# A change to a kernel

A Trainium2 kernel in raw Bass. Each change is traced through the code before it is run; then its result is given, and at the end why.

## The inputs

From the reference program:

~~~python
kernel_name = 'mk_flamingo_gated_d2_seqx_r8_10b4d6'
~~~

The reference program's inputs, by name, type and shape:

~~~text
x: float32 [4, 256, 256]
ctx_1024: float32 [4, 1601, 128]
mask_BxS2_bf1: bool [4, 1601]
g_xattn: float32 [2]
g_ffn: float32 [2]
L0_xattn_Wq: float32 [256, 256]
L0_xattn_bq: float32 [256]
L0_xattn_Wk: float32 [128, 256]
L0_xattn_bk: float32 [256]
L0_xattn_Wv: float32 [128, 256]
L0_xattn_bv: float32 [256]
L0_xattn_Wkv_dca: float32 [128, 512]
L0_xattn_bkv_dca: float32 [512]
L0_xattn_qn_w: float32 [16]
L0_xattn_qn_b: float32 [16]
L0_xattn_kn_w: float32 [16]
L0_xattn_kn_b: float32 [16]
L0_xattn_kn_dca_w: float32 [16]
L0_xattn_kn_dca_b: float32 [16]
L0_xattn_Wo: float32 [256, 256]
L0_xattn_bo: float32 [256]
L0_ffn_sw1: float32 [128, 256]
L0_ffn_swg: float32 [128, 256]
L0_ffn_sw2: float32 [256, 128]
L0_ffn_rw1: float32 [16, 128, 64]
L0_ffn_rwg: float32 [16, 128, 64]
L0_ffn_rw2: float32 [16, 64, 128]
L0_ffn_Wg: float32 [16, 256]
L0_ffn_Wdown: float32 [64, 256]
L0_ffn_Wup: float32 [256, 64]
L0_ffn_biases: float32 [16]
L1_xattn_Wq: float32 [256, 2048]
L1_xattn_Wk: float32 [128, 1024]
L1_xattn_Wv: float32 [128, 1024]
L1_xattn_Wo: float32 [2048, 256]
L1_ffn_W_up: float32 [1024, 256]
L1_ffn_W_gate: float32 [1024, 256]
L1_ffn_W_down: float32 [256, 1024]
~~~

## The kernel

This version passes the check below. Parts that the changes do not touch are left out, as marked.

~~~python
from contextlib import ExitStack
import concourse.bass as bass
from concourse import mybir
F32 = mybir.dt.float32
BF16 = mybir.dt.bfloat16
U8 = mybir.dt.uint8
I32 = mybir.dt.int32
ALU = mybir.AluOpType
ACT = mybir.ActivationFunctionType
AX = mybir.AxisListType
B, S, D, KD = 4, 256, 256, 128
S2, NDCA = 1601, 16
NMAIN = S2 - NDCA
NKT = 13
TAIL = S2 - 12 * 128
TMAIN = NMAIN - 12 * 128
H = 16
NT = B * S // 128
E = 16
NG = B * 8
SCALE1 = 1.0 / float(128.0 ** 0.5)
NEG = 1e30
HALF = 801
INS = ["x", "ctxT", "ctxk", "mrow", "mcol", "mtail", "gates", "wk0", "wv0", "wo0", "bo0", "prm",
# ... lines 25 to 28 left out
NF = 3
STEPPED = ((1, 0), (1, 1), (1, 2))
def part(gen, n):
    for _ in range(n):
        next(gen)
        yield
def chain(*gens):
    for g in gens:
        if g is not None:
            yield from g
class Plan:
    def __init__(self):
        self.slot, self.fills = {}, [0] * 8
        self.norms, self.rowed, self.turns = [], set(), 0
        self.main, self.ffn = [], []
        self.stage0()
        self.stage1()
        self.stage2()
        self.stage3()
    def fill(self, bank, *piece):
        self.slot[piece] = (bank, self.fills[bank])
        self.fills[bank] += 1
# ... lines 51 to 70 left out
        ring, known, rowed = [0], set(), set()
        def piece(*p, bank=None):
            if bank is not None:
                self.fill(bank, *p)
            to.append(p)
        def first_batch(bank, qs):
            def keys(kt):
                piece("kv", 0, kt, bank=bank())
            def turned(hf, c):
                piece("kt", 0, hf, c, bank=bank())
            def slots(hf):
                for p in range(4 * hf, 4 * hf + 4):
                    if p % 2 == 0:
                        piece("qr", 0, p, bank=bank())
                        yield
                    for c in range(4):
                        piece("kr", 0, p, c, bank=bank())
                        if c == 3:
                            known.add((0, p))
                        yield
                    if hf and p < 7:
                        piece("lr", 0, p - 3)
# ... lines 93 to 172 left out
            def bank():
                ring[0] += 1
                return banks[(ring[0] - 1) % len(banks)]
            def queries():
                yield from self.norm(to, 0, b)
                for t in range(2):
                    piece("q", b, t, bank=bank())
                    yield
# ... lines 181 to 248 left out
        def finish(g):
            piece("oA", g)
            yield
            piece("oB", g, bank=7)
            yield
            if g % 4 == 3:
                piece("oC", g // 4, bank=7)
                yield
                piece("oD", g // 4, bank=7)
                yield
                yield from self.norm(to, 1, g // 4)
        mxs = chain(*[maxima(g) for g in range(16)])
        og, paced = iter(()), [0]
        def early():
            for _ in range(3):
                yield
            piece("w1ld")
            for _ in range(4):
                yield
            piece("wold")
            yield
            piece("sel")
            yield
            yield from routed(to, 0, 3)
# ... lines 273 to 293 left out
        def pace(half):
            while paced[0] * 26 < (2 * (s + LEAD0) + half) * 29:
                next(mxs, None)
                paced[0] += 1
# ... lines 298 to 344 left out
    def stage1(self):
        to = self.main
        def piece(*p, bank=None):
            if bank is not None:
                self.fill(bank, *p)
            to.append(p)
        def fold():
            for h in range(H):
                piece("fold", h, bank=7)
                yield
# ... lines 355 to 377 left out
        def tail(ch, banks):
            for i in range(4):
                piece("tl", ch, i, bank=banks[i])
                yield
        ends = chain(self.last, self.routed(to, 1, 7))
        work = chain(fold(), context())
        def values():
            for q in range(3):
                piece("vc", 0, q)
                yield
        first, self.second = self.maxima(0), self.maxima(1)
        ahead = chain(self.qproj(0, 7), part(first, 10), self.qproj(1, 7), first, values(), part(self.second, EARLY1))
        for s in range(2 * E + 2):
            if s < 2 * E:
                for k in (1, 0, 2):
                    self.fill(3 * (s % 2) + k, "up", s, k)
                piece("up", s)
            next(ends, None)
# ... lines 396 to 420 left out
    def qproj(self, g, bank=4):
        self.fill(bank, "qp", g)
        self.main.append(("qp", g))
        yield
        yield
        self.main.append(("ql", g))
        yield
    def turn(self, g, first):
        self.turns += g > 0
        return 4 + self.turns % 3 if g else first
    def maxima(self, g):
        for k in range(9):
            if k < 8:
                self.fill(self.turn(g, 4), "md", g, k // 2, k % 2)
                self.main.append(("md", g, k // 2, k % 2))
                yield
            if k:
                self.fill(self.turn(g, 5), "mb", g, (k - 1) // 2, (k - 1) % 2)
                self.main.append(("mb", g, (k - 1) // 2, (k - 1) % 2))
                yield
        self.main.append(("mf", g))
        yield
        yield
        yield
        self.fill(7, "m1n", g)
        self.main.append(("m1n", g))
        yield
        self.rowed.add(g)
        self.main.append(("m1r", g))
        yield
    def stage2(self):
        to = self.main
        rowed = self.rowed
        ntile = [0]
        def piece(*p, bank=None):
            if bank is not None:
                self.fill(bank, *p)
            to.append(p)
        def masked(b):
            assert b < 2 or ("m1n", 8 * (b - 1) - 1) in self.slot
            assert ("m1n", 8 * b) not in self.slot
            for k in range(7):
                piece("mk", b, k)
                yield
        def context(b):
            piece("cxl", b)
            yield
            yield
            for kind in ("cx", "cz", "cy"):
                for half in range(2):
                    piece(kind, b, half)
                    yield
        def values(b):
            piece("vl", b)
            yield
            for q in range(3):
                piece("vc", b, q)
                yield
            yield
# ... lines 480 to 495 left out
        def finish(g):
# ... lines 497 to 500 left out
            if last:
                piece("xh", 0)
                self.fill(4, "o1p", B - 1, 0)
                piece("o1h", 0)
            piece("o1b", g, bank=7)
            yield
            if last:
                self.fill(5, "o1p", B - 1, 1)
                piece("o1h", 1)
            piece("o1c", g)
# ... lines 511 to 516 left out
        def later(tile):
            while now[0] < tile:
                yield
# ... lines 520 to 525 left out
        def pace(half):
            while paced[0] * 26 < (2 * (s + LEAD1) + half) * 24:
                next(mgs, None)
                paced[0] += 1
# ... lines 530 to 558 left out
        def piece(*p, bank=None):
            if bank is not None:
                self.fill(bank, *p)
            to.append(p)
        def halves(ch):
            piece("xh", ch)
            yield
        def project(ch, banks):
            for i in range(4):
                piece("pj", ch, i, bank=banks[i])
                yield
# ... lines 570 to 587 left out
    def __init__(self, eng):
        self.eng, self.passed = eng, {}
    def wait_ge(self, sem, value):
        if self.passed.get(id(sem), 0) < value:
            self.passed[id(sem)] = value
            self.eng.wait_ge(sem, value)
class Count:
    def __init__(self, sem):
        self.sem, self.n = sem, 0
    def up(self, by=1):
        self.n += by
        return by
def program(nc, a, out):
    root = ExitStack()
    with root:
        T, V, A, G, SP = nc.tensor, nc.vector, nc.scalar, nc.gpsimd, nc.sync
        pe, dve, act, pool, sp = Queue(T), Queue(V), Queue(A), Queue(G), Queue(SP)
        plan = Plan()
        slot = plan.slot
        def sem(name):
            return root.enter_context(nc.semaphore(name))
        full = [sem(f"full{i}") for i in range(8)]
        free = [sem(f"free{i}") for i in range(8)]
        def filled(*p):
            i, n = slot[p]
            return full[i], n + 1
        def emptied(*p):
            i, n = slot[p]
            return free[i], n + 1
        pe_chain, dve_chain, act_chain, pool_chain = (Count(sem(n)) for n in ("pe_own", "dve_own", "act_own", "pool_own"))
        arena = root.enter_context(nc.sbuf_tensor("arena", [128, 207 * 256], F32))
        class Region:
            def __init__(self, lo, hi=207 * 1024):
                self.at, self.hi = lo, hi
        keep = Region(0)
        def sb(name, shape, dt=F32, region=keep):
            n = 1
            for v in shape[1:]:
                n *= v
            size = (n * {F32: 4, BF16: 2, U8: 1}[dt] + 63) // 64 * 64
            lo = region.at
            region.at += size
            assert region.at <= region.hi, (name, region.at, region.hi)
            t_ = arena[0:shape[0], lo // 4:(lo + size) // 4]
            if dt != F32:
                t_ = t_.bitcast(dt)
            t_ = t_[:, 0:n]
            if len(shape) > 2:
                ax = "abcde"[:len(shape) - 1]
                t_ = t_.rearrange(f"p ({' '.join(ax)}) -> p {' '.join(ax)}", **dict(zip(ax, shape[1:])))
            return t_
        def mm(out_, lhsT, rhs, start=True, stop=True):
            return T.matmul(out_, lhsT, rhs, start=start, stop=stop, skip_group_check=True)
        BK = [root.enter_context(nc.psum_tensor(f"BK{i}", [128, 512], F32)) for i in range(8)]
        x_sb = sb("x_sb", [128, NT, D])
        idn = sb("idn", [128, 128])
# ... lines 644 to 654 left out
        KB = 1024
# ... lines 656 to 676 left out
        Q = sb("Q", [128, 2, 8, 256], BF16, L0b)
# ... lines 678 to 737 left out
        M1h, M1l = (sb(f"M1{i}", [128, 2, H, 128], BF16, Region(p0_at + 8 * KB * i, p0_at + 8 * KB * (i + 1))) for i in range(2))
        CTa, CTb = Region(base, va1_at), Region(va1_at, p0_at)
        ctl = sb("ctl", [128, B, S2], BF16, CTa)
        dch = [sb(f"dch{b}", [128, S2 - 256], BF16, CTa) for b in range(B)]
        cth = sb("cth", [128, B, S2], BF16, CTb)
        MK = Region(kst1_at, q_end - 16 * KB)
        mb8 = sb("mb8", [128, S2], U8, MK)
# ... lines 745 to 748 left out
        qh = sb("qh", [128, 3, 512], BF16, MK)
        ql = sb("ql", [128, 3, 512], BF16, MK)
        rl = sb("rl", [128, 3, 512], BF16, MK)
        CK, L1 = Region(81 * KB, kst1_at), Region(q_end)
        SM = Region(p0_at + 16 * KB, 81 * KB)
        ckh = sb("ckh", [128, B, NKT, 128], BF16, CK)
        ckl = sb("ckl", [128, B, NKT, 128], BF16, CK)
        junk = sb("junk", [128, 512], BF16, CTa)
        P1 = [sb(f"P1_{i}", [128, 512], F32, CK) for i in range(NR)]
        mcb = sb("mcb", [128, B, NKT], F32, CK)
        mc8 = sb("mc8", [128, B, 12], U8, CK)
        mt8 = sb("mt8", [128, B], U8, CK)
        mp1 = sb("mp1", [128, 4, 2], F32, CTb)
        mm1 = sb("mm1", [128, 4], F32, CTb)
        onb = sb("onb", [128, 128], BF16, CTb)
        on1 = sb("on1", [128, 128], F32, CTb)
        ones = sb("ones", [128, 128], F32, CTb)
        dn = sb("dn", [128, 8], F32, CTb)
        mng = sb("mng", [4, 2, 128], BF16, CTb)
        Ph = [sb(f"Ph_{i}", [128, 512], BF16, (L1, CTb)[i == 0]) for i in range(NR)]
        Pl = [sb(f"Pl_{i}", [128, 512], BF16, (L1, SM)[i == 0]) for i in range(NR)]
        ckf = sb("ckf", [128, NKT, 128], F32, L1)
        low_ = arena[:, (L1.at - 6656) // 4:(L1.at - 6656) // 4 + 256].bitcast(BF16)
        mrw = sb("mrw", [128, 2, 512], BF16, SM)
        acc = sb("acc", [128, 2, 512], F32, L1)
        dg = sb("dg", [128, 4, 128], F32, SM)
        rc = sb("rc", [128, 512], F32, L1)
        oN = sb("oN", [128, H, S], F32, L1)
        tw = [sb(f"tw{i}", [128, 2048], BF16, L1) for i in range(3)]
        wr = sb("wr", [128, 2048], F32, L1)
        asum = sb("asum", [128, 3], F32, L1)
        as4 = sb("as4", [128, 4], F32, L1)
        sc = sb("sc", [128, 3], F32, L1)
        hs_ = sb("hs_", [128, 3, 2], F32, L1)
        F1 = Region(base, 107 * KB)
        ctf = [ctf0] + [wr[:, 0:S2]] * 3
        p_at = rwv[:, 0:2048].bitcast(BF16)
# ... lines 786 to 798 left out
        rowd = [nc.dram_tensor(f"rowd{i}", (16, 128), BF16, kind="Internal").ap() for i in range(2)]
# ... lines 800 to 810 left out
        rows = [sem(f"rows{i}") for i in range(2)]
        bounced1 = [sem(f"bounced1{i}") for i in range(2)]
        rows1 = [sem(f"rows1{i}") for i in range(2)]
        stored = sem("stored")
# ... lines 815 to 826 left out
        def slots_read(queue, b, hf_):
            if b == 1:
                queue.wait_ge(*filled("kr", 0, 4 * hf_ + 3, 3))
            elif b:
                queue.wait_ge(slotted[hf_], 384 * (b - 1))
        def scaled(b, r):
            return (scaled_pool, 5 * b - 4 + r) if b else (scaled_dve, r or 5)
        def summed(u):
            return (ss_dve, u + 1) if u < 5 else (ss_pool, u - 4)
        def q_split(b):
            return 11 * b if b else 5
        def k_split(b, hf_, c):
            return 11 * b + 1 + 5 * hf_ + c if b else 6 * hf_ + c
# ... lines 840 to 844 left out
        def split(u):
            on_pool, n = splits[u]
            return (lo_pool if on_pool else lo_dve), n
        def rows_of(kt):
            return (128, 128 * kt) if kt < 12 else (TAIL, 1536)
        def heads(ap):
            return ap.rearrange("p (h d) -> p h d", d=16)
        def norm_buffer(turn):
            return xn if turn else kc[:, 14:16, :]
        def norm_before(turn, b):
            k = plan.norms.index((turn, b))
            return plan.norms[k - 1] if k else None
# ... lines 857 to 869 left out
        def dve_norm_root(turn, b, part):
            sl = slice(2 * b, 2 * b + 2)
            if part == 0:
                dve.wait_ge(stat1, 8 * (turn - 1) + 2 * b + 2)
                V.tensor_scalar(rsq[:, sl], mv[:, sl, 1], 1e-5, None, ALU.add).then_inc(dve_chain.sem, dve_chain.up())
            dve_root_step(rsq[:, sl], rst[:, sl], rtt[:, :], part, root1)
# ... lines 876 to 901 left out
        def act_norm_root(turn, b):
            sl = slice(2 * b, 2 * b + 2)
            act.wait_ge(cst_set, 1)
            act.wait_ge(stat1, 8 * (turn - 1) + 2 * b + 2) if turn else act.wait_ge(stat0, 2 * b + 2)
            A.activation(rsq[:, sl], mv[:, sl, 1], ACT.Sqrt, bias=cst[:, 0:1]).then_inc(root1 if turn else root0, 1)
        def act_norm_copy(turn, b):
            act.wait_ge(*filled("ln", turn, b))
            if turn == 2:
                A.copy(xq[:, :, b, 0, :], BK[7][:, :].rearrange("p (c n) -> p c n", c=2)).then_inc(xq_high, 1)
                return
            A.copy(xnT[:, :, 256 * b:256 * b + 256],
                   BK[7][:, :].rearrange("p (c n) -> p c n", c=2)).then_inc(free[7], 1)
        def dve_norm_low(b):
            dve.wait_ge(*filled("ln", 2, b))
            dve.wait_ge(xq_high, b + 1)
            V.tensor_tensor(xq[:, :, b, 1, :], BK[7][:, :].rearrange("p (c n) -> p c n", c=2), xq[:, :, b, 0, :],
                            ALU.subtract).then_inc(free[7], 1)
        xq_high, m1_staged, m1_split = (sem(n) for n in ("xq_high", "m1_staged", "m1_split"))
        def pe_norm_turn(turn, b):
            buf = norm_buffer(turn)
            i, n = slot["ln", turn, b]
            pe.wait_ge(ld_id, 16)
            pe.wait_ge(free[i], n)
            pe.wait_ge(norm1, 8 * (turn - 1) + 2 * b + 2) if turn else pe.wait_ge(norm0, 2 * b + 2)
            for k in range(2):
                for c in range(2):
                    j = 2 * c + k
                    t = T.transpose(BK[7][:, 128 * j:128 * j + 128], buf[:, k, 128 * c:128 * c + 128], idn[:, :])
            t.then_inc(full[7], 1)
        mask_done, mk_done, mx_ready = (sem(n) for n in ("mask_done", "mk_done", "mx_ready"))
        def mask_temp(b):
            at = wr_at if b else p_at
            return at[:, 0:S2], at[:, 1632:1632 + S2]
        def dve_mask(b, k):
# ... lines 936 to 952 left out
            elif k == 4:
# ... lines 954 to 956 left out
                dve.wait_ge(dve_chain.sem, dve_chain.n)
                V.tensor_scalar(mst[:, 6:7], mst[:, 5:6], 1.0, None, ALU.max).then_inc(dve_chain.sem, dve_chain.up())
                dve.wait_ge(dve_chain.sem, dve_chain.n)
                V.reciprocal(mst[:, 7:8], mst[:, 6:7]).then_inc(dve_chain.sem, dve_chain.up())
# ... lines 961 to 971 left out
        def pool_mask(b, k):
            if k == 6:
                kept, _ = mask_temp(b)
                pool.wait_ge(mk_done, b + 1)
                if b >= 2:
                    pool.wait_ge(*filled("mb", 8 * (b - 1) - 1, 3, 1))
                for lo, hi in ((0, 401), (401, HALF)):
                    G.tensor_copy(cmb[:, b % 2, lo:hi], kept[:, S2 - HALF + lo:S2 - HALF + hi])
                    t = G.tensor_tensor(cmd[:, b % 2, lo:hi], kept[:, lo:hi], kept[:, S2 - HALF + lo:S2 - HALF + hi],
                                        ALU.subtract)
                t.then_inc(mx_ready, 1)
        rw_split, sel_done, z3_done, wt_zeroed, xl_done, hs_done, pw3_done, r2_done, dn_done, ct_done, ct_high = (
            sem(n) for n in ("rw_split", "sel_done", "z3_done", "wt_zeroed", "xl_done", "hs_done", "pw3_done", "r2_done",
                             "dn_done", "ct_done", "ct_high"))
        ct_step, ct_step_high = sem("ct_step"), sem("ct_step_high")
        ac_done = sem("ac_done")
        mcb_done, q_high, max1_done, p_high, p_low, summed1, pv_done, diag_done, ck_high, ck_low, tern_done = (
            sem(n) for n in ("mcb_done", "q_high", "max1_done", "p_high", "p_low", "summed1", "pv_done",
                             "diag_done", "ck_high", "ck_low", "tern_done"))
        l1_set, t_lt, t_half, dn_recip, pv_taken = (sem(n) for n in ("l1_set", "t_lt", "t_half", "dn_recip", "pv_taken"))
        def prep_over(queue):
            queue.wait_ge(*filled("qr", B - 1, 6))
            queue.wait_ge(*emptied("kt", B - 1, 1, 3))
            queue.wait_ge(*split(11 * B - 2))
            queue.wait_ge(*split(11 * B - 1))
            queue.wait_ge(*scaled(B - 1, 4))
            for hf_ in range(2):
                queue.wait_ge(slotted[hf_], 384 * (B - 1))
        def project1(i, t2, lo, hi):
            for h in range(lo, hi):
                t = mm(BK[i][:, 0:256], oN[:, h, 128 * t2:128 * t2 + 128], N1[:, h, :], start=(h == 0), stop=(h == H - 1))
            return t
        def tensor_main():
            for piece in plan.main:
                kind, arg = piece[0], piece[1:]
                i, n = slot.get(piece, (None, None))
                if n is not None:
                    pe.wait_ge(free[i], n)
                if kind == "ln3":
# ... lines 1011 to 1020 left out
                elif kind == "q":
# ... lines 1022 to 1024 left out
                    pe.wait_ge(wk_centred, 2)
                    mm(BK[i][:, 0:256], xnT[:, 0, tok:tok + 128], wk[:, 2, :], stop=False)
                    mm(BK[i][:, 0:256], xnT[:, 1, tok:tok + 128], wk[:, 3, :], start=False).then_inc(full[i], 1)
                elif kind == "qt":
                    b, = arg
                    pe.wait_ge(*scaled(b, 0))
                    for j in range(4):
                        t = T.transpose(BK[i][:, 128 * j:128 * j + 128],
                                        kc[:, 14 + j % 2, 128 * (j // 2):128 * (j // 2) + 128], idn[:, :])
                    t.then_inc(full[i], 1)
                elif kind == "kt":
# ... lines 1036 to 1038 left out
                    if c < 3:
                        for j in range(4):
                            t = T.transpose(BK[i][:, 128 * j:128 * j + 128], kc[:, 4 * c + j, cs], idn[:, :])
                    else:
                        T.transpose(BK[i][:, 0:TAIL], kc[0:TAIL, 12, cs], idn[0:TAIL, 0:TAIL])
                        t = T.transpose(BK[i][:, 128:128 + TAIL], kc[0:TAIL, 13, cs], idn[0:TAIL, 0:TAIL])
                    t.then_inc(full[i], 1)
                elif kind == "bvt":
                    pe.wait_ge(bv_done, 1)
                    for c in range(2):
                        t = T.transpose(BK[i][:, 128 * c:128 * c + 128], wv[:, 2, 128 * c:128 * c + 128], idn[:, :])
                    t.then_inc(full[i], 1)
                elif kind == "bvo":
                    pe.wait_ge(*emptied("bvt"))
                    pe.wait_ge(ld_wo, 16)
                    mm(BK[i][:, 0:256], ocT[:, 0, 0:128], wo[:, 0, :], stop=False)
                    mm(BK[i][:, 0:256], ocT[:, 1, 0:128], wo[:, 1, :], start=False).then_inc(full[i], 1)
                elif kind == "qr":
                    b, p = arg
# ... lines 1058 to 1065 left out
                elif kind == "kr":
# ... lines 1067 to 1072 left out
                    mm(BK[i][:, 0:m], rsb[:, p % 4, 0, :], kth[p // 4][:, w_], stop=False)
                    mm(BK[i][:, 0:m], rsb[:, p % 4, 1, :], ktl[p // 4][:, w_], start=False).then_inc(full[i], 1)
                elif kind == "mx":
                    g, u, c = arg
# ... lines 1077 to 1096 left out
                elif kind == "mneg":
                    g, = arg
                    pe.wait_ge(max_done, g + 1)
                    T.transpose(BK[i][0:16, 0:128], mmx[:, g % 2, :], idn[:, :]).then_inc(full[i], 1)
                elif kind == "sc":
                    s, = arg
# ... lines 1103 to 1187 left out
                elif kind == "wt":
# ... lines 1189 to 1191 left out
                    for k in range(4):
                        t = T.transpose(BK[i][0:64, 128 * k:128 * k + 128],
                                        pw3[:, 4 * ch + k, :, :].rearrange("p a e -> p (a e)"), idn[:, :])
                    t.then_inc(full[i], 1)
                elif kind == "up":
# ... lines 1197 to 1199 left out
                    for m in (1, 0):
                        i, n = slot["up", s, m]
                        pe.wait_ge(free[i], n)
                        pe.wait_ge(rw_split, 8)
                        mm(BK[i][:, :], rwh[:, m, 128 * e:128 * e + 128], xl[:, ch, :], stop=False)
                        mm(BK[i][:, :], rwl[:, m, 128 * e:128 * e + 128], xl[:, ch, :], start=False).then_inc(full[i], 1)
                    i, n = slot["up", s, 2]
                    pe.wait_ge(free[i], n)
                    pe.wait_ge(sel_done, 1)
# ... lines 1209 to 1221 left out
                elif kind == "tl":
# ... lines 1223 to 1226 left out
                    pe.wait_ge(ld_moe["sw2"], 16)
                    mm(o, hsh[:, ch, 128 * k:128 * k + 128], w2[:, :], stop=False)
                    pe.wait_ge(ac_done, ch + 1)
                    pe.wait_ge(ld_moe["Wu"], 16)
                    mm(o, xlX[:, 128 * k:128 * k + 128], wu_[:, :], start=False).then_inc(full[i], 1)
                elif kind == "qp":
                    g, = arg
                    b = g // 8
                    pe.wait_ge(*emptied("ln", 2, b))
                    pe.wait_ge(m1_split, H)
                    for j in range(2):
                        for dt in range(2):
                            o, high, xh_ = BK[i][:, 256 * j:256 * j + 256], M1h[:, dt, 2 * (g % 8) + j, :], xq[:, dt, b, 0, :]
                            mm(o, high, xh_, start=(dt == 0), stop=False)
                            mm(o, high, xq[:, dt, b, 1, :], start=False, stop=False)
                            t = mm(o, M1l[:, dt, 2 * (g % 8) + j, :], xh_, start=False, stop=(dt == 1))
                    t.then_inc(full[i], 1)
                elif kind in ("md", "mb"):
                    g, u, hf_ = arg
                    lo, hi = ((0, 512), (512, HALF))[hf_]
                    pe.wait_ge(q_high, g + 1)
                    pe.wait_ge(mx_ready, g // 8 + 1)
                    mm(BK[i][:, 0:hi - lo], qh[:, g % 3, 128 * u:128 * u + 128],
                       (cmd if kind == "md" else cmb)[:, g // 8 % 2, lo:hi]).then_inc(full[i], 1)
                elif kind == "m1n":
                    g, = arg
                    pe.wait_ge(max1_done, g + 1)
                    T.transpose(BK[7][0:4, 0:128], mm1[:, :], idn[:, :]).then_inc(full[7], 1)
                elif kind == "s1":
                    s, = arg
                    g, kt = s // NKT, s % NKT
                    b, r, m = g // 8, g % 3, rows_of(kt)[0]
                    ks = slice(128 * kt, 128 * kt + m)
                    high = cth[:, b, ks] if kt < 2 else dch[b][:, 128 * kt - 256:128 * kt - 256 + m]
                    o = BK[i][0:m, :]
                    pe.wait_ge(*emptied("qp", g))
                    if kt < 2:
                        pe.wait_ge(rows1[g % 2], 16 * (g // 2 + 1))
                        pe.wait_ge(l1_set, 4)
                        mm(o, onb[:, 0:m], mrw[:, g % 2, :], stop=False)
                    mm(o, high, qh[:, r, :], start=False, stop=False)
                    mm(o, high, ql[:, r, :], start=False, stop=False)
                    mm(o, ctl[:, b, ks], qh[:, r, :], start=False).then_inc(full[i], 1)
                elif kind == "v1":
                    s, = arg
                    g, kt = s // NKT, s % NKT
                    b, k, m = g // 8, s % NR, rows_of(kt)[0]
                    j = 2 + g % 2
                    pe.wait_ge(p_low, s + 1)
                    pe.wait_ge(ck_low, 3 * b + 3)
                    if kt == 0:
                        pe.wait_ge(pv_taken, g - 1)
                    mm(BK[j][:, :], ckh[0:m, b, kt, :], Ph[k][0:m, :], start=(kt == 0), stop=False)
                    mm(BK[j][:, :], ckl[0:m, b, kt, :], Ph[k][0:m, :], start=False, stop=False)
                    mm(BK[j][:, :], ckh[0:m, b, kt, :], Pl[k][0:m, :], start=False,
                       stop=(kt == NKT - 1)).then_inc(pv_done, 1)
                elif kind == "o1a":
                    g, = arg
# ... lines 1285 to 1293 left out
                elif kind == "o1h":
                    t2, = arg
                    i, n = slot["o1p", B - 1, t2]
                    pe.wait_ge(free[i], n)
                    pe.wait_ge(pv_taken, 8 * B - 1)
# ... lines 1299 to 1308 left out
        def dve_tokens_low(ch):
            dve.wait_ge(xh_done, ch + 1)
            V.tensor_tensor(xlo[:, ch, :, :], xnT[:, :, 512 * ch:512 * ch + 512], xh[:, ch, :, :],
                            ALU.subtract).then_inc(xlo_done, 1)
        def act_tokens_high(ch):
            act.wait_ge(*emptied("ln", 3, 2 * ch))
            act.wait_ge(*emptied("ln", 3, 2 * ch + 1))
            A.copy(xh[:, ch, :, :], xnT[:, :, 512 * ch:512 * ch + 512]).then_inc(xh_done, 1)
        def vector_main():
# ... lines 1318 to 1327 left out
            for piece in plan.main:
# ... lines 1329 to 1374 left out
                elif kind == "scale":
                    b, r = arg
                    lo, hi, m = ((14, 16, 128), (0, 4, 128), (4, 8, 128), (8, 12, 128), (12, 14, TAIL))[r]
                    if b == 0:
                        dve.wait_ge(ss_root, r or 5)
                        V.reciprocal(ss[0:m, lo:hi, :], ss[0:m, lo:hi, :]).then_inc(ss_recip, 1)
                        v = kc[0:m, lo:hi, :].rearrange("p k (h d) -> p (k h) d", d=16)
                        dve.wait_ge(ss_recip, r or 5)
                        V.tensor_tensor(v, v, ss[0:m, lo:hi, :].rearrange("p k h -> p (k h)").unsqueeze(2)
                                        .to_broadcast([m, (hi - lo) * 16, 16]), ALU.mult).then_inc(scaled_dve, 1)
# ... lines 1385 to 1405 left out
                elif kind == "mx":
                    g, u, c = arg
                    dve.wait_ge(full[i], n + 1)
                    dve.wait_ge(max_done, g - 1)
                    V.tensor_reduce(mxp[:, g % 2, u, c:c + 1], BK[i][:, :], AX.X, ALU.max).then_inc(free[i], 1)
                elif kind == "mt":
                    g, r = arg
# ... lines 1413 to 1416 left out
                    V.tensor_reduce(mmx[:, g % 2, 8 * r + 4:8 * r + 8], mb[:, :, TMAIN:TAIL], AX.X,
                                    ALU.max).then_inc(free[i], 1)
                elif kind == "mm":
                    g, = arg
                    dve.wait_ge(*emptied("mt", g, 0))
                    dve.wait_ge(*emptied("mt", g, 1))
                    V.tensor_reduce(mmx[:, g % 2, :].rearrange("p (r k v) -> p r k v", r=2, k=2)[:, :, 0, :],
                                    mxp[:, g % 2, :, :].rearrange("p (r v) c -> p r v c", r=2), AX.X,
                                    ALU.max).then_inc(max_done, 1)
                elif kind == "mneg":
                    g, = arg
# ... lines 1428 to 1467 left out
                elif kind == "ra":
# ... lines 1469 to 1479 left out
                    for k in range(4 * ch, 4 * ch + 4):
                        V.max(m8[:, k, :], pb[:, k, :]).then_inc(dve_chain.sem, dve_chain.up())
                elif kind == "rb":
                    ch, = arg
# ... lines 1484 to 1530 left out
                elif kind == "up":
                    s, = arg
                    k = s % 2
                    (g1, n1), (g3, n3) = slot["up", s, 0], slot["up", s, 2]
                    dve.wait_ge(r2_done, s + 1)
                    dve.wait_ge(full[g1], n1 + 1)
# ... lines 1537 to 1557 left out
                elif kind == "ql":
                    g, = arg
                    i, n = slot["qp", g]
                    dve.wait_ge(full[i], n + 1)
                    dve.wait_ge(q_high, g + 1)
                    V.tensor_tensor(ql[:, g % 3, :], BK[i][:, :], qh[:, g % 3, :], ALU.subtract).then_inc(free[i], 1)
                elif kind == "mb":
                    g, u, hf_ = arg
                    k, w = 8 * g + 2 * u + hf_, (512, HALF - 512)[hf_]
                    dve.wait_ge(full[i], n + 1)
                    dve.wait_ge(*emptied("md", g, u, hf_))
                    dve.wait_ge(p_used, 208)
                    dve.wait_ge(max1_done, g)
                    if k:
                        dve.wait_ge(*emptied("mb", (k - 1) // 8, (k - 1) % 8 // 2, (k - 1) % 2))
                    V.tensor_tensor_reduce(out=junk[:, 0:w], in0=BK[i][:, 0:w], in1=rl[:, k % 3, 0:w], scale=1.0,
                                           scalar=-3e38, op0=ALU.add, op1=ALU.max,
                                           accum_out=mp1[:, u, hf_:hf_ + 1]).then_inc(free[i], 1)
                elif kind == "mf":
                    g, = arg
                    dve.wait_ge(*emptied("mb", g, 3, 1))
                    V.tensor_reduce(mm1[:, :], mp1[:, :, :], AX.X, ALU.max).then_inc(max1_done, 1)
                elif kind == "m1n":
                    g, = arg
                    dve.wait_ge(full[7], n + 1)
                    dve.wait_ge(bounced1[g % 2], 16 * (g // 2))
                    V.tensor_scalar(mng[:, g % 2, :], BK[7][0:4, 0:128], -1e20, -1.0, ALU.max, ALU.mult).then_inc(free[7], 1)
                elif kind == "r1":
                    s, = arg
                    k, m = s % NR, rows_of(s % NKT)[0]
                    dve.wait_ge(p_high, s + 1)
                    if s < NR:
                        dve.wait_ge(*filled("oD", B - 1))
                    dve.wait_ge(pv_done, s - NR + 1)
                    V.tensor_tensor(Pl[k][0:m, :], P1[k][0:m, :], Ph[k][0:m, :], ALU.subtract).then_inc(p_low, 1)
                elif kind == "o1a":
                    dve.wait_ge(full[7], n + 1)
                    V.tensor_scalar(dn[:, 0:4], BK[7][:, 0:4], 1e-30, None, ALU.max).then_inc(free[7], 1)
                    dve.wait_ge(free[7], n + 1)
                    V.reciprocal(dn[:, 4:8], dn[:, 0:4]).then_inc(dn_recip, 1)
                elif kind == "o1c":
                    g, = arg
                    h = 2 * (g % 8)
                    j = 2 + g % 2
                    dve.wait_ge(*emptied("o1b", g))
# ... lines 1603 to 1650 left out
        def scalar_main():
            for piece in plan.main:
# ... lines 1653 to 1832 left out
                elif kind == "s1":
# ... lines 1834 to 1843 left out
                    if s >= NR:
                        go, ko = (s - NR) // NKT, (s - NR) % NKT
                        act.wait_ge(summed1, 12 * go + max(ko, 1))
                    A.activation(P1[k][0:m, :], BK[i][0:m, :], ACT.Exp, scale=SCALE1,
                                 bias=mcb[0:m, b, kt:kt + 1]).then_inc(free[i], 1)
# ... lines 1849 to 1870 left out
        def gpsimd_main():
# ... lines 1872 to 1889 left out
            for piece in plan.main:
# ... lines 1891 to 1996 left out
                elif kind == "l1set":
# ... lines 1998 to 2000 left out
                    G.memset(ones[:, :], 1.0).then_inc(l1_set, 1)
                    G.memset(onb[:, :], 1.0).then_inc(l1_set, 1)
                    G.memset(mrw[:, :, :], 0.0).then_inc(l1_set, 1)
        def sync_main():
            SP.dma_start(wk[:, :, :], a["wk0"]).then_inc(ld_wk, 16)
# ... lines 2006 to 2008 left out
            SP.dma_start(x_sb[:, 0:2, :], xv[:, 0:2, :]).then_inc(ld_x[0], 16)
            SP.dma_start(idn[:, :], a["ident"]).then_inc(ld_id, 16)
            SP.dma_start(gat[:, :], a["gates"].partition_broadcast(128)).then_inc(ld_g, 16)
            SP.dma_start(rsf, a["rsel"]).then_inc(ld_rs, 16)
# ... lines 2013 to 2017 left out
            for piece in plan.main:
# ... lines 2019 to 2036 left out
                elif kind == "mneg":
# ... lines 2038 to 2040 left out
                    sp.wait_ge(rows[k], 32 * (g // 2))
                    SP.dma_start(rowd[k], mneg[:, k, :]).then_inc(bounced[k], 16)
                elif kind == "mrow":
                    g, = arg
                    b, qd, k = g // 4, g % 4, g % 2
                    sp.wait_ge(bounced[k], 16 * (g // 2 + 1))
                    for r in range(2):
                        SP.dma_start(Q[64 * r + 48:64 * r + 50, b % 2, 2 * qd:2 * qd + 2, :],
                                     rowd[k][8 * r:8 * r + 8, :].rearrange("(k p t) n -> k p (t n)", k=2, p=2)
                                     ).then_inc(rows[k], 16)
                elif kind == "moeld":
# ... lines 2052 to 2080 left out
                    b, = arg
                    sp.wait_ge(*filled("up", 2 * E - 1, 2))
                    sp.wait_ge(ck_low, 3 * b)
                    SP.dma_start(ckf[:, 0:12, :], a["ctxk"][b, 0:1536, :].rearrange("(k p) d -> p k d", p=128)
                                 ).then_inc(ld_l1["ctxk"], 16)
                    SP.dma_start(ckf[0:TAIL, 12, :], a["ctxk"][b, 1536:S2, :]).then_inc(ld_l1["ctxk"], 16)
                elif kind == "cxl":
                    b, = arg
                    sp.wait_ge(ct_done, 2 * b)
                    sp.wait_ge(mx_ready, b)
                    SP.dma_start(ctf[b], a["ctxT"][b]).then_inc(ld_ctf[b], 16)
                elif kind == "mk" and arg[0] and arg[1] == 0:
                    b = arg[0]
                    sp.wait_ge(mask_done, b)
                    SP.dma_start(mb8[:, :], a["mrow"][b].partition_broadcast(128)).then_inc(ld_row, 16)
                elif kind == "m1r":
                    g, = arg
                    k = g % 2
                    sp.wait_ge(*emptied("m1n", g))
                    sp.wait_ge(rows1[k], 16 * (g // 2))
                    SP.dma_start(rowd[k][0:4, :], mng[:, k, :]).then_inc(bounced1[k], 16)
                    sp.wait_ge(bounced1[k], 16 * (g // 2 + 1))
                    sp.wait_ge(l1_set, 4)
                    if g >= 2:
                        sp.wait_ge(*filled("s1", 13 * (g - 1) - 1))
                    SP.dma_start(mrw[0:1, k, :], rowd[k][0:4, :].rearrange("(o u) n -> o (u n)", o=1)
                                 ).then_inc(rows1[k], 16)
                elif kind == "twl":
                    k, = arg
                    sp.wait_ge(tern_done, 4 * k)
                    sp.wait_ge(mx_ready, 4)
                    SP.dma_start(wr[:, :], a[("wup", "wgate", "wdown")[k]]).then_inc(ld_l1["tern"], 16)
                elif kind == "mcl":
                    sp.wait_ge(ct_done, 2)
                    SP.dma_start(mc8[:, :, :], a["mcol"]).then_inc(ld_l1["mcol"], 16)
                    SP.dma_start(mt8[0:TAIL, :], a["mtail"]).then_inc(ld_l1["mtail"], 16)
        gs_done, sg_done, h_high, h_low_pool, h_low_dve = (
            sem(n) for n in ("gs_done", "sg_done", "h_high", "h_low_pool", "h_low_dve"))
        def low(n):
            ch, e = n // 8, n % 8
            return (h_low_pool, 6 * ch + e + 1) if e < 6 else (h_low_dve, 2 * ch + e - 5)
        def tensor_ffn():
            for piece in plan.ffn:
                kind, arg = piece[0], piece[1:]
                i, n = slot.get(piece, (None, None))
                if n is not None:
                    pe.wait_ge(free[i], n)
                if kind == "ln3":
                    pe_norm_turn(*arg)
                elif kind == "hid":
                    k, = arg
                    ch, es = k // 8, slice(128 * (k % 8), 128 * (k % 8) + 128)
                    for w, key in ((up_w, "hu"), (ga_w, "hg")):
                        i, n = slot[key, k]
                        pe.wait_ge(free[i], n)
                        pe.wait_ge(xh_done, ch + 1)
                        mm(BK[i][:, :], w[:, 0, es], xh[:, ch, 0, :], stop=False)
                        mm(BK[i][:, :], w[:, 1, es], xh[:, ch, 1, :], start=False, stop=False)
                        pe.wait_ge(xlo_done, ch + 1)
                        mm(BK[i][:, :], w[:, 0, es], xlo[:, ch, 0, :], start=False, stop=False)
                        mm(BK[i][:, :], w[:, 1, es], xlo[:, ch, 1, :], start=False).then_inc(full[i], 1)
                elif kind == "pj":
                    ch, k = arg
# ... lines 2144 to 2149 left out
        def vector_ffn():
            V.tensor_tensor(gs[:, :], tg[:, 3:4], sc[:, 2:3], ALU.mult).then_inc(gs_done, 1)
            for piece in plan.ffn:
                kind, arg = piece[0], piece[1:]
                i, n = slot.get(piece, (None, None))
                if kind == "ln1":
                    dve_norm_stats(*arg)
# ... lines 2157 to 2208 left out
        def gpsimd_ffn():
            for piece in plan.ffn:
                kind, arg = piece[0], piece[1:]
                if kind in ("hid", "hs"):
                    k, = arg
                    late = k if kind == "hs" else k - 1
                    if late >= 0 and late % 8 < 6:
                        pool.wait_ge(h_high, late + 1)
                        G.tensor_tensor(hlo[:, late // 8, late % 8, :], hf[:, late % NF, :], hhi[:, late // 8, late % 8, :],
                                        ALU.subtract).then_inc(h_low_pool, 1)
        def sync_ffn():
            for piece in plan.ffn:
                if piece[0] == "pj" and piece[2] % 2:
                    tk = 4 * piece[1] + piece[2]
                    sp.wait_ge(*emptied(*piece))
                    sp.wait_ge(*emptied("pj", piece[1], piece[2] - 1))
                    SP.dma_start(outd[:, tk // 2, :, :], fin[:, tk - 1:tk + 1, :]).then_inc(stored, 16)
            sp.wait_ge(stored, 64)
        def tensor_program():
            tensor_main()
            tensor_ffn()
        def vector_program():
            vector_main()
            vector_ffn()
        def scalar_program():
            scalar_main()
            scalar_ffn()
        def gpsimd_program():
            gpsimd_main()
            gpsimd_ffn()
        def sync_program():
            sync_main()
            sync_ffn()
# ... lines 2242 to 2246 left out
def layout(i):
    import numpy as np
    def f(n):
        return np.asarray(i[n])
    def kt(w, c=2):
        return w.reshape(c, 128, -1).transpose(1, 0, 2)
# ... lines 2253 to 2261 left out
    def col(w):
        return np.tile(w, 8)
# ... lines 2264 to 2307 left out
def kernel(**inputs):
# ... lines 2309 to 2314 left out
    for name in INS:
        v = laid[name]
        arrays[f"in_{name}"] = v
        aps[name] = nc.dram_tensor(f"in_{name}", v.shape, _mybir.dt.from_np(v.dtype), kind="ExternalInput").ap()
    out = nc.dram_tensor("out_0", (4, 256, 256), _mybir.dt.float32, kind="ExternalOutput").ap()
# ... lines 2320 to 2323 left out
~~~

## The check

Each version is built for the chip and then run in the instruction-level simulator with its race detector on. The run must end, and the outputs must be finite and agree with the reference within bounds. A version can fail by a data race, a semaphore race, a deadlock, NaN or inf, wrong values, a read of memory that it has not written, or a refusal by the build. The simulator fills memory that was never written with NaN and refuses most reads of bytes that still belong to an earlier tile.

## Change 1, to the kernel above

~~~diff
--- before.py
+++ after.py
@@ -442,8 +442,6 @@
         yield
         yield
         yield
-        self.fill(7, "m1n", g)
-        self.main.append(("m1n", g))
         yield
         self.rowed.add(g)
         self.main.append(("m1r", g))
@@ -457,8 +455,8 @@
                 self.fill(bank, *p)
             to.append(p)
         def masked(b):
-            assert b < 2 or ("m1n", 8 * (b - 1) - 1) in self.slot
-            assert ("m1n", 8 * b) not in self.slot
+            assert b < 2 or 8 * (b - 1) - 1 in self.rowed
+            assert 8 * b not in self.rowed
             for k in range(7):
                 piece("mk", b, k)
                 yield
@@ -764,7 +762,7 @@
         on1 = sb("on1", [128, 128], F32, CTb)
         ones = sb("ones", [128, 128], F32, CTb)
         dn = sb("dn", [128, 8], F32, CTb)
-        mng = sb("mng", [4, 2, 128], BF16, CTb)
+        mng = sb("mng", [128, 2, 4], BF16, CTb)
         Ph = [sb(f"Ph_{i}", [128, 512], BF16, (L1, CTb)[i == 0]) for i in range(NR)]
         Pl = [sb(f"Pl_{i}", [128, 512], BF16, (L1, SM)[i == 0]) for i in range(NR)]
         ckf = sb("ckf", [128, NKT, 128], F32, L1)
@@ -988,6 +986,7 @@
         mcb_done, q_high, max1_done, p_high, p_low, summed1, pv_done, diag_done, ck_high, ck_low, tern_done = (
             sem(n) for n in ("mcb_done", "q_high", "max1_done", "p_high", "p_low", "summed1", "pv_done",
                              "diag_done", "ck_high", "ck_low", "tern_done"))
+        max1_neg = sem("max1_neg")
         l1_set, t_lt, t_half, dn_recip, pv_taken = (sem(n) for n in ("l1_set", "t_lt", "t_half", "dn_recip", "pv_taken"))
         def prep_over(queue):
             queue.wait_ge(*filled("qr", B - 1, 6))
@@ -1248,10 +1247,6 @@
                     pe.wait_ge(mx_ready, g // 8 + 1)
                     mm(BK[i][:, 0:hi - lo], qh[:, g % 3, 128 * u:128 * u + 128],
                        (cmd if kind == "md" else cmb)[:, g // 8 % 2, lo:hi]).then_inc(full[i], 1)
-                elif kind == "m1n":
-                    g, = arg
-                    pe.wait_ge(max1_done, g + 1)
-                    T.transpose(BK[7][0:4, 0:128], mm1[:, :], idn[:, :]).then_inc(full[7], 1)
                 elif kind == "s1":
                     s, = arg
                     g, kt = s // NKT, s % NKT
@@ -1263,7 +1258,7 @@
                     if kt < 2:
                         pe.wait_ge(rows1[g % 2], 16 * (g // 2 + 1))
                         pe.wait_ge(l1_set, 4)
-                        mm(o, onb[:, 0:m], mrw[:, g % 2, :], stop=False)
+                        mm(o, onb[:, 0:m], mrw[:, g % 2, :].rearrange("p (n u) -> p u n", u=4), stop=False)
                     mm(o, high, qh[:, r, :], start=False, stop=False)
                     mm(o, high, ql[:, r, :], start=False, stop=False)
                     mm(o, ctl[:, b, ks], qh[:, r, :], start=False).then_inc(full[i], 1)
@@ -1577,11 +1572,9 @@
                     g, = arg
                     dve.wait_ge(*emptied("mb", g, 3, 1))
                     V.tensor_reduce(mm1[:, :], mp1[:, :, :], AX.X, ALU.max).then_inc(max1_done, 1)
-                elif kind == "m1n":
-                    g, = arg
-                    dve.wait_ge(full[7], n + 1)
+                    dve.wait_ge(max1_done, g + 1)
                     dve.wait_ge(bounced1[g % 2], 16 * (g // 2))
-                    V.tensor_scalar(mng[:, g % 2, :], BK[7][0:4, 0:128], -1e20, -1.0, ALU.max, ALU.mult).then_inc(free[7], 1)
+                    V.tensor_scalar(mng[:, g % 2, :], mm1[:, :], -1e20, -1.0, ALU.max, ALU.mult).then_inc(max1_neg, 1)
                 elif kind == "r1":
                     s, = arg
                     k, m = s % NR, rows_of(s % NKT)[0]
@@ -2096,9 +2089,9 @@
                 elif kind == "m1r":
                     g, = arg
                     k = g % 2
-                    sp.wait_ge(*emptied("m1n", g))
+                    sp.wait_ge(max1_neg, g + 1)
                     sp.wait_ge(rows1[k], 16 * (g // 2))
-                    SP.dma_start(rowd[k][0:4, :], mng[:, k, :]).then_inc(bounced1[k], 16)
+                    SP.dma_start(rowd[k][0:4, :].rearrange("a (b u) -> (a b) u", u=4), mng[:, k, :]).then_inc(bounced1[k], 16)
                     sp.wait_ge(bounced1[k], 16 * (g // 2 + 1))
                     sp.wait_ge(l1_set, 4)
                     if g >= 2:
~~~

### Trace

1. The hunks in order.
 - Plan `maxima`: the "m1n" piece and its bank 7 fill go; the yields stay.
 - `masked`: the asserts now test `self.rowed`.
 - `mng`: [4, 2, 128] becomes [128, 2, 4], BF16, in CTb.
 - New semaphore `max1_neg`.
 - PE: the transpose of `mm1` into BK[7] goes.
 - PE "s1": the moving operand is `mrw` read as "p (n u) -> p u n".
 - DVE: the negation moves into "mf", reads `mm1`, and increments `max1_neg`.
 - SP "m1r": waits `max1_neg`, and `rowd[k][0:4, :]` is written as 128 rows of 4.

2. Do the four index maps agree? `mng[n, k, u]` holds the value for query n of tile u. The DRAM view "a (b u) -> (a b) u" with u=4 has a step 128 and count 4, b step 4 and count 32, u step 1. Since 32*4 = 128, a and b merge, and row n lies at flat 4n+u. The shapes are [128, 4] on both sides. The readback "(o u) n -> o (u n)" is the flat 512, so `mrw[0, k, 4n+u]` holds (n, u). The matmul view walks u outer, n inner: column 128u+n takes element 4n+u. For n=0,u=0 this is 0 to column 0; for n=5,u=2, element 22 to column 261; for n=127,u=3, element 511 to column 511. Old column order was u*128+n, the order of `qh[:, g % 3, 128 * u:128 * u + 128]`. The values match.

3. Is the stepped moving operand legal? It is [128, 4, 128], partition in dim 0, later steps 1 and 4 elements inside one row of 512. It has 512 moving elements, and the output is `BK[i][0:m, :]`, 512 fp32, one bank. Dim 0 still steps one row, as the Trainium skill's SBUF page requires. Whether the builder compares operand ranks is not visible; element counts agree. A step of four bf16 costs speed at most.

4. Can the DVE negation read `mm1` early? The reduce is followed by `dve.wait_ge(max1_done, g + 1)`, and the reduce itself is increment g+1 of that semaphore. This matters: the VectorE page says program order does not make a same-engine read-after-write safe. The wait supplies it. Operands are [128, 4] F32 in and [128, 4] BF16 out, both SBUF, both starting at partition 0. The scalars -1e20, -1.0 and operations max, mult are unchanged, and the old transpose only moved the values.

5. Can mf(g+1) overwrite `mm1` while the negation of g still reads? No DVE wait names `max1_neg`. mf(g+1) waits `emptied("mb", g + 1, 3, 1)`, whose increment comes from a DVE instruction issued after the negation of g. For g=0: negation 0, then eight mb instructions of group 1, each chained on its predecessor's `free`, then mf(1). The skill gives VectorE a strict FIFO queue, and the next op starts when the pipe has emptied. Printed "mm" leans on the same relation, reading `mxp` after waiting only for the later "mt" releases. An eight-instruction chain separates the read from the write, so the read has finished.

6. WAR on `mng` against the DMA: slot g%2, wait `bounced1[g % 2] >= 16 * (g // 2)`. g=0 and 1 wait 0; g=2 waits 16, the bounce of group 0; g=31 waits 240, the fifteenth on its parity, group 29. Each slot is free before reuse.

7. SP: `max1_neg >= g + 1` with one increment per group, so g=0 needs 1 and g=31 needs 32. It has a single incrementer, and SP alone waits on it. `rowd[k]` is rewritten after `rows1[k] >= 16 * (g // 2)`, the previous readback. What about the layer-0 readback of `rowd`? "mb" waits `p_used, 208` (16 groups times 13) on DVE before mf(0), and `max1_neg` follows it; the old path through `free[7]` drew on that same DVE wait. The exact increment of `p_used` is left out.

8. Could the earlier `bounced1` wait close a cycle? DVE now meets it at mf(g), a few pieces before the old "m1n". The producer is m1r(g-2), two maxima groups earlier in `plan.main`. Its bounce is issued before its own `filled("s1", ...)` wait; SP must first pass m1r(g-3), which waits the last s1 of group g-5... recomputed: m1r(g) waits s1 index 13(g-1)-1, the last of group g-2, so m1r(g-3) waits group g-5. At g=2 only m1r(0)'s bounce is needed. The stage 2 interleaving is partly left out, yet the dependence reaches back by whole groups and moves only by a few pieces.

9. Bank 7 counts: `fill` no longer counts "m1n", and its one `full[7]` and one `free[7]` increment went with it. Other pieces take counts from `slot`, so the numbering remains consistent. Printed users of "m1n" are all removed; left-out lines cannot be checked for one.

10. The asserts: `self.rowed.add(g)` runs one yield after the old fill. "8*b not in rowed" is looser. "8*(b-1)-1 in rowed" is stricter by one yield, for b=2 (group 7) and b=3 (group 15). Where `masked` is started is left out; stage 2 holds `rowed = self.rowed`, so its schedule has that set at hand. This stays the open point.

11. Memory: old `mng` took 2*128*2 = 512 bytes, the new one 16 rounded to 64. `Ph_0`, later in CTb, starts 448 bytes lower, inside bytes CTb already owned. The new mng covers 128 partitions instead of 4, but its first write follows the `p_used` wait, as do those of `mp1` and `mm1` beside it. `Ph_0` now covers former `mng` bytes. `mrw` rows 1 to 127 stay zero from the memset, guarded by `l1_set, 4` on SP and PE. `mrw` reuse waits s1 of group g-2 as before.

12. Weighing: the riskiest new access is the negation reading `mm1`, closed by `dve.wait_ge(max1_done, g + 1)`, with the layout closed by the 4n+u arithmetic. The residual risk is the stricter assert and the unseen builder check on operand ranks. No printed line shows a fault, so a pass is forecast.

Verdict before the run: it passes the check (chance of passing: 80 in 100).

### Result

The version passed the check. It also gave the right result on a Trainium2 chip.

## Why change 1 passed

A near version deadlocked:

~~~text
DeadlockException: Deadlock detected!
simulate(): machine quiescent with 7 timeline(s) still parked — deadlock:
  Core 0: PE waits for ACT, ACT waits for PE.
  Core 0: PE is stuck at I-5633 (EventSemaphore, just before kernel.py:636): free4 (Sem112) is 281 and must be >= 282. ACT I-17842 (Activation, kernel.py:1856) would add 1, but comes 10 instructions after I-17826, where ACT is stuck; 151 more instructions would add to it.
  Core 0: ACT is stuck at I-17826 (TensorCopy, kernel.py:1823): full0 (Sem100) is 214 and must be >= 215. PE I-5644 (Matmult, kernel.py:636) would add 1, but comes 8 instructions after I-5633, where PE is stuck; 169 more instructions would add to it.
[cut]
~~~

From that version to this one:

~~~diff
--- before.py
+++ after.py
@@ -440,4 +440,6 @@
                 yield
         self.main.append(("mf", g))
+        yield
+        yield
         yield
         yield
~~~

The place that the run below shows breaking is the yield count of `maxima`, not the new buffer. The change removes the "m1n" piece but keeps its yields: sixteen over `md` and `mb`, four between `mf` and `m1r`, one after. That is 21, and `qproj` adds three, making 24. Stage 2 spends them with `while paced[0] * 26 < (2 * (s + LEAD1) + half) * 24`: 24 steps per 26 halves, the two halves of 13 key tiles. That `mgs` joins the two generators is likely; its definition is left out.

The near version lacks two yields after `mf`, so a group has 22 steps and later pieces come two steps sooner per group. PE, ACT and the other engines each walk the one `plan.main` list, with each engine stopped at its own waits. There PE stopped for free4 at 282, held at 281, which ACT I-17842 would raise. ACT was stuck ten instructions earlier at I-17826 for full0 at 215, which PE I-5644 gives eight instructions after the stall. The ACT instructions behind these ids are in left-out lines. The deciding rule, from the two runs, 24 steps passing and 22 deadlocking: when work is removed, the step count and the constant in `pace` should be kept in agreement.

The data path holds by `dve.wait_ge(max1_done, g + 1)` and by 4n+u in both views.

The trace in hindsight. The forecast was right. One sentence is too wide: step 5 says that the next op starts when the pipe has emptied, but a Vector op that is not held starts earlier; its conclusion rests on the FIFO order and on the eight "mb" instructions, each waiting for its predecessor's release. Steps 2, 4 and 7 carried the data and semaphore argument. Step 1 noted that "the yields stay", yet no later step counted them against the 24 in `pace`, so the deadlock the near version shows was not closed; step 8 tested a cycle only through `bounced1`, and called the interleaving partly left out. Step 3 left the builder's view of operand ranks open, and steps 9 and 10 left unseen "m1n" users and the stricter assert to left-out lines; the pass settles all three for the build and the simulator, and the chip result was also right.

To carry over. When a piece is removed from a generator that a fixed-ratio pacer drives, recount its yields against the pacer's constant: here 16 + 4 + 1 + 3 = 24.
